# A change to a kernel

A Trainium2 kernel in Tile for eight cores. Each change is traced through the code before it is run; then its result is given, and at the end why.

## The inputs

From the reference program:

~~~python
kernel_name = 'mk_conv_attn_hybrid_d2_conv_nchw128_38bfab'
~~~

The reference program's inputs, by name, type and shape, before any split over the cores:

~~~text
x: bfloat16 [32, 128, 32, 32]
L0_conv_gamma: bfloat16 [128]
L0_conv_beta: bfloat16 [128]
L0_conv_w_in: bfloat16 [256, 128]
L0_conv_b_in: bfloat16 [256]
L0_conv_w_ih: bfloat16 [512, 256]
L0_conv_b_ih: bfloat16 [512]
L0_conv_w_hh: bfloat16 [512, 512]
L0_conv_b_hh: bfloat16 [512]
L0_conv_w_out: bfloat16 [128, 512]
L0_conv_b_out: bfloat16 [128]
L1_attn_Wq: bfloat16 [128, 128]
L1_attn_bq: bfloat16 [128]
L1_attn_Wk: bfloat16 [128, 128]
L1_attn_bk: bfloat16 [128]
L1_attn_Wv: bfloat16 [128, 128]
L1_attn_bv: bfloat16 [128]
L1_attn_Wo: bfloat16 [128, 128]
L1_attn_bo: bfloat16 [128]
L1_attn_Ws: bfloat16 [128, 1]
L1_attn_bs: bfloat16 [1]
L1_ffn_gate_w: bfloat16 [64, 128]
L1_ffn_gate_b: bfloat16 [64]
L1_ffn_weight1: bfloat16 [64, 129, 512]
L1_ffn_weight2: bfloat16 [64, 513, 128]
~~~

## The kernel

This version passes the check below. Parts that the changes do not touch are left out, as marked.

~~~python
import numpy as np
import ml_dtypes
from concourse import mybir
import concourse.bass as bass
import concourse.tile as tile
from concourse.kernels.custom_comms.mesh import tile_mesh_allgather_device, tile_mesh_alltoall_device
F32 = mybir.dt.float32
BF = mybir.dt.bfloat16
F16 = mybir.dt.float16
I32 = mybir.dt.int32
AF = mybir.ActivationFunctionType
OP = mybir.AluOpType
AX = mybir.AxisListType
PE = mybir.EngineType.PE
ACT = mybir.EngineType.Activation
NCORES = 8
NB = 4
S = 1024
SEG = 16
L = S // SEG
WU = 36
NCOL = SEG * NB
GR = 8
CC = GR * NCOL
SW = 32
SWU = 96
NIT = 13
NEG = -1.0e30
CLAMP = -1.0e29
DECAY = float(np.exp(np.float32(-0.1)))
GROUPS = [list(range(8))]
ORD = [(0, 0), (1, 1), (1, 0), (0, 2), (1, 2), (2, 0), (0, 1), (0, 3),
       (1, 3), (2, 2), (2, 1), (2, 3), (3, 0), (3, 1), (3, 3), (3, 2)]
LAST = {m: [o for o in ORD if o[0] == m][-1] for m in range(4)}
def input_shard_spec():
    c8 = ("core_a", "core_b", "hbm")
    return {"x": (c8, None, None, None),
            "L1_ffn_weight1": (c8, None, None),
            "L1_ffn_weight2": (c8, None, None)}
def _consts():
# ... lines 41 to 56 left out
    perm = np.zeros((3, 128, 128), np.float32)
    dmask = np.zeros((128, 32), np.float32)
    idx = {}
    for b in range(NB):
        for w in range(32):
            idx[(b, w)] = b * 32 + w
    for (b, w), p in idx.items():
        dmask[p, w] = 1.0
        for j in range(3):
            if w - 1 - j >= 0:
                perm[j, idx[(b, w - 1 - j)], p] = 1.0
    return g, np.concatenate([m0, m1, m2], axis=1), grow.reshape(128, 256), perm, dmask
def kernel(tc, ins, outs):
    nc = tc.nc
    out = outs[0]
    g_np, mask_np, grow_np, perm_np, dmask_np = _consts()
    g_t = nc.inline_tensor(g_np, name="cst_g")
    mask_t = nc.inline_tensor(mask_np.astype(ml_dtypes.bfloat16), name="cst_mask")
    grow_t = nc.inline_tensor(grow_np.astype(ml_dtypes.bfloat16), name="cst_grow")
    perm_t = nc.inline_tensor(perm_np, name="cst_perm")
    dmask_t = nc.inline_tensor(dmask_np, name="cst_dmask")
    id_bf_t = nc.inline_tensor(np.eye(128, dtype=ml_dtypes.bfloat16), name="cst_idb")
    id_h_t = nc.inline_tensor(np.eye(128, dtype=np.float16), name="cst_idh")
    with tc.sbuf_pool(name="keep", bufs=1) as kp:
        _body(tc, nc, ins, out, kp, g_t, mask_t, grow_t, id_bf_t, id_h_t, perm_t, dmask_t)
def _col(ap):
    return ap.rearrange("(p o) -> p o", o=1)
def _rowv(ap):
    return ap.rearrange("(o f) -> o f", o=1)
def _body(tc, nc, ins, out, kp, g_t, mask_t, grow_t, id_bf_t, id_h_t, perm_t, dmask_t):
    V, A, G, T = nc.vector, nc.scalar, nc.gpsimd, nc.tensor
    X = kp.tile([128, NB, S], BF, name="X")
# ... lines 89 to 91 left out
    idb = kp.tile([128, 128], BF, name="idb")
    idh = kp.tile([128, 128], F16, name="idh")
    nc.scalar.dma_start(out=idb[:], in_=id_bf_t[:, :])
    nc.scalar.dma_start(out=idh[:], in_=id_h_t[:, :])
    def colv(name, key=None):
        t = kp.tile([128, 1], F32, name=name + "_c")
        nc.gpsimd.dma_start(out=t[:], in_=_col(ins[key or name]))
        return t
    gamma, beta = colv("L0_conv_gamma"), colv("L0_conv_beta")
    bq, bk = colv("L1_attn_bq"), colv("L1_attn_bk")
    bob_r = kp.tile([2, 128], BF, name="bob_r")
    nc.gpsimd.dma_start(out=bob_r[0:1, :], in_=_rowv(ins["L0_conv_b_out"]))
    nc.gpsimd.dma_start(out=bob_r[1:2, :], in_=_rowv(ins["L1_attn_bo"]))
    WsB = kp.tile([128, 128], F32, name="WsB")
    wsum = kp.tile([128, 1], F32, name="wsum")
    bs_c = kp.tile([128, 1], F32, name="bs_c")
    perm = kp.tile([128, 3, 128], F32, name="perm")
    nc.gpsimd.dma_start(out=perm[:], in_=perm_t[:, :, :].rearrange("j p q -> p j q"))
    dmask = kp.tile([128, 32], F32, name="dmask")
    nc.gpsimd.dma_start(out=dmask[:], in_=dmask_t[:, :])
    b_in = kp.tile([128, 2], F32, name="b_in")
    nc.gpsimd.dma_start(out=b_in[:], in_=ins["L0_conv_b_in"].rearrange("(m p) -> p m", p=128))
    bh2 = kp.tile([128, 2, 4], F32, name="bh2")
    nc.gpsimd.dma_start(out=bh2[:, 0, :], in_=ins["L0_conv_b_ih"].rearrange("(m p) -> p m", p=128))
    nc.gpsimd.dma_start(out=bh2[:, 1, :], in_=ins["L0_conv_b_hh"].rearrange("(m p) -> p m", p=128))
    bh = kp.tile([128, 4], F32, name="bh")
    V.tensor_tensor(bh[:], bh2[:, 0, :], bh2[:, 1, :], OP.add)
    ws_r = kp.tile([1, 129], BF, name="ws_r")
    nc.gpsimd.dma_start(out=ws_r[:, 0:128], in_=ins["L1_attn_Ws"].rearrange("p o -> o p"))
    nc.gpsimd.dma_start(out=ws_r[:, 128:129], in_=_col(ins["L1_attn_bs"]))
    bv_c = kp.tile([128, 1], BF, name="bv_c")
    nc.gpsimd.dma_start(out=bv_c[:], in_=_col(ins["L1_attn_bv"]))
    Wq = kp.tile([128, 128], BF, name="Wq")
    Wk = kp.tile([128, 128], BF, name="Wk")
    nc.gpsimd.dma_start(out=Wq[:], in_=ins["L1_attn_Wq"][:, :])
    nc.gpsimd.dma_start(out=Wk[:], in_=ins["L1_attn_Wk"][:, :])
    maskc = kp.tile([128, 640], BF, name="maskc")
    nc.gpsimd.dma_start(out=maskc[:], in_=mask_t[:, :])
    grow0 = kp.tile([128, 8, 32], BF, name="grow0")
    nc.gpsimd.dma_start(out=grow0[:], in_=grow_t[:, :].rearrange("p (n s) -> p n s", s=32))
    bqs = kp.tile([128, 1], F32, name="bqs")
    V.tensor_scalar(bqs[:], bq[:], float(1.0 / np.sqrt(128.0)), None, OP.mult)
    ones_bf = kp.tile([128, 128], BF, name="ones_bf")
    V.memset(ones_bf[:], 1.0)
    inv128 = kp.tile([128, 128], BF, name="inv128")
    V.memset(inv128[:], 1.0 / 128.0)
    WinT = kp.tile([128, 256], BF, name="WinT")
    WihT = kp.tile([128, 2, 512], BF, name="WihT")
    WhhT = kp.tile([128, 4, 512], BF, name="WhhT")
    WoutT = kp.tile([128, 4, 128], BF, name="WoutT")
    gwz = kp.tile([128, 2, 128], BF, name="gwz")
    Wvo = kp.tile([128, 128], F16, name="Wvo")
    bvo = kp.tile([1, 128], BF, name="bvo")
    b1T = kp.tile([128, 4, 8], F32, name="b1T")
    b2T = kp.tile([128, 8], F32, name="b2T")
    Acoef = kp.tile([128, NB], F32, name="Acoef")
    Bcoef = kp.tile([128, NB], F32, name="Bcoef")
    with tc.sbuf_pool(name="hd", bufs=1) as hp, tc.psum_pool(name="hps", bufs=1) as pp:
        Gm = hp.tile([128, 128], F32, name="Gm")
        nc.scalar.dma_start(out=Gm[:], in_=g_t[:, :])
        w_hh = hp.tile([128, 4, 512], BF, name="w_hh")
        nc.scalar.dma_start(out=w_hh[:], in_=ins["L0_conv_w_hh"].rearrange("(m p) k -> p m k", p=128))
        w_ih = hp.tile([128, 4, 256], BF, name="w_ih")
        nc.scalar.dma_start(out=w_ih[:], in_=ins["L0_conv_w_ih"].rearrange("(m p) k -> p m k", p=128))
        w_in = hp.tile([128, 2, 128], BF, name="w_in")
        nc.scalar.dma_start(out=w_in[:], in_=ins["L0_conv_w_in"].rearrange("(m p) k -> p m k", p=128))
        w_out = hp.tile([128, 512], BF, name="w_out")
        nc.scalar.dma_start(out=w_out[:], in_=ins["L0_conv_w_out"][:, :])
        Wv = hp.tile([128, 128], BF, name="Wv")
        nc.scalar.dma_start(out=Wv[:], in_=ins["L1_attn_Wv"][:, :])
        Wo = hp.tile([128, 128], BF, name="Wo")
        nc.scalar.dma_start(out=Wo[:], in_=ins["L1_attn_Wo"][:, :])
        gw = hp.tile([64, 128], BF, name="gw")
        nc.scalar.dma_start(out=gw[:], in_=ins["L1_ffn_gate_w"][:, :])
        b1r = hp.tile([8, 512], BF, name="b1r")
        nc.scalar.dma_start(out=b1r[:], in_=ins["L1_ffn_weight1"][:, 128, :])
        b2r = hp.tile([8, 128], BF, name="b2r")
        nc.scalar.dma_start(out=b2r[:], in_=ins["L1_ffn_weight2"][:, 512, :])
        st = hp.tile([128, NB, 2, 6], F32, name="st")
        mv = hp.tile([128, NB, 2], F32, name="mv")
        q2 = hp.tile([128, NB, 2], F32, name="q2")
# ... lines 173 to 180 left out
        gps = pp.tile([128, NB, 2], F32, name="gps")
        T.matmul(gps[:].rearrange("p a b -> p (a b)"), lhsT=Gm[:], rhs=q2[:].rearrange("p a b -> p (a b)"), start=True, stop=True)
        gs = hp.tile([128, NB, 2], F32, name="gs")
        V.tensor_copy(gs[:], gps[:])
        tmp = hp.tile([128, NB], F32, name="tmp")
        r = hp.tile([128, NB], F32, name="r")
        epsc = kp.tile([128, 1], F32, name="epsc")
# ... lines 188 to 192 left out
        dm = hp.tile([128, NB], F32, name="dm")
        V.tensor_tensor(dm[:], m_, gs[:, :, 0], OP.subtract)
        V.tensor_tensor(dm[:], dm[:], r[:], OP.mult)
        e2 = hp.tile([128, NB], F32, name="e2")
        V.tensor_tensor(e2[:], v_, r[:], OP.mult)
        V.tensor_tensor(e2[:], e2[:], r[:], OP.mult)
        t2 = hp.tile([128, NB], F32, name="t2")
        V.tensor_tensor(t2[:], dm[:], dm[:], OP.mult)
        V.tensor_tensor(e2[:], e2[:], t2[:], OP.add)
        mine = hp.tile([128, 2], F32, name="mine")
        every = hp.tile([128, 8, 2], F32, name="every")
# ... lines 204 to 209 left out
        bnst = hp.tile([128, 2], F32, name="bnst")
        V.tensor_reduce(bnst[:], every[:].rearrange("p r f -> p f r"), AX.X, OP.add)
        V.tensor_scalar(bnst[:], bnst[:], 1.0 / 32.0, None, OP.mult)
        bv2 = hp.tile([128, 1], F32, name="bv2")
# ... lines 214 to 220 left out
        c0 = hp.tile([128, 1], F32, name="c0")
# ... lines 222 to 224 left out
        ptp = [pp.tile([128, 8, 128], BF, name=f"ptp{i}") for i in range(2)]
# ... lines 226 to 244 left out
        wsp = pp.tile([128, 129], F32, name="wsp")
        T.matmul(wsp[:], lhsT=ones_bf[0:1, 0:128], rhs=ws_r[:], start=True, stop=True)
        V.tensor_copy(WsB[:], wsp[:, 0:128])
        V.tensor_copy(bs_c[:], wsp[:, 128:129])
        V.tensor_reduce(wsum[:], WsB[:], AX.X, OP.add)
        wvt = hp.tile([128, 128], BF, name="wvt")
        pt = pp.tile([128, 8, 128], BF, name="ptx")
# ... lines 252 to 262 left out
        pvo = pp.tile([128, 2, 128], F32, name="pvo")
# ... lines 264 to 267 left out
    NT = NB * 8
    L16 = kp.tile([128, NB, S], F16, name="L16")
    QT = kp.tile([128, NB, S], F16, name="QT")
    KT = kp.tile([128, NB, S], F16, name="KT")
    TT = kp.tile([128, NT, 128], F32, name="TT")
    W1 = kp.tile([128, 8, 512], BF, name="W1")
    nc.gpsimd.dma_start(out=W1[:], in_=ins["L1_ffn_weight1"][:, 0:128, :].rearrange("e d h -> d e h"))
    W2 = kp.tile([128, 8, 4, 128], BF, name="W2")
    for j in range(4):
        nc.gpsimd.dma_start(out=W2[:, :, j, :], in_=ins["L1_ffn_weight2"][:, j * 128:(j + 1) * 128, :].rearrange("e p o -> p e o"))
    MV = kp.tile([128, 32, 2], F32, name="MV")
    RS = kp.tile([128, 32], F32, name="RS")
    NMR = kp.tile([128, 32], F32, name="NMR")
    CW = kp.tile([128, 32], F32, name="CW")
    SCALE = float(1.0 / np.sqrt(128.0))
    def seg_view(ap):
        return ap.rearrange("p b t -> p (b t)").rearrange("p (q t) -> p t q", t=L)
    def rsqrt_newton(dst, src, n, pool):
        v = pool.tile([128, n], F32, name="nw_v")
        y = pool.tile([128, n], F32, name="nw_y")
        a = pool.tile([128, n], F32, name="nw_a")
        V.tensor_scalar(v[:], src, 1e-5, None, OP.add)
        V.tensor_single_scalar(y[:].bitcast(I32), v[:].bitcast(I32), 1, OP.logical_shift_right)
        V.tensor_scalar(y[:].bitcast(I32), y[:].bitcast(I32), -1.0, float(0x5F3759DF), OP.mult, OP.add)
        for i in range(3):
            V.tensor_tensor(a[:], y[:], y[:], OP.mult)
            V.scalar_tensor_tensor(a[:], a[:], -0.5, v[:], OP.mult, OP.mult)
            V.scalar_tensor_tensor(dst if i == 2 else y[:], a[:], 1.5, y[:], OP.add, OP.mult)
    NS = WU + L
    with tc.sbuf_pool(name="rn", bufs=1) as rp:
        Hb = rp.tile([128, 4, NB, S], F16, name="Hb")
        inp = rp.tile([128, 2, L, NCOL], F16, name="inp")
        biasT = rp.tile([128, 4, 512], F32, name="biasT")
        for m in range(4):
            V.tensor_copy(biasT[:, m, :], bh[:, m:m + 1].to_broadcast([128, 512]))
        hz = rp.tile([128, 4, NB, SEG], F16, name="hz")
        G.memset(hz[:], 0.0)
        with tc.psum_pool(name="xgp", bufs=1) as xp, tc.psum_pool(name="wps", bufs=2) as wp, \
                tc.psum_pool(name="tpp", bufs=1) as tpp, tc.sbuf_pool(name="cw", bufs=2) as cw, \
                tc.sbuf_pool(name="hwp", bufs=6) as hwp:
            xb = [xp.tile([128, 512], F32, name=f"xb{i}") for i in range(5)]
            bank = {}
# ... lines 310 to 312 left out
            for c in range(NS // 2):
# ... lines 314 to 317 left out
                for mm in range(4):
                    bank[(mm, c)] = (xb[cur_bank[mm]], (c - start_of[mm]) * 2 * NCOL, c == start_of[mm])
            st8 = {}
            def grp_xn(g):
                xn = cw.tile([128, GR, NB, SEG], F16, name="xn")
                xv = seg_view(X[:])
                for b in range(NB):
                    G.tensor_scalar(xn[:, :, b, :], xv[:, g * GR:(g + 1) * GR, b * SEG:(b + 1) * SEG],
                                    Acoef[:, b:b + 1], Bcoef[:, b:b + 1], OP.mult, OP.add)
                st8[g] = xn
            def grp_z(g, k):
                zp = wp.tile([128, 512], F32, name="w")
                T.matmul(zp[:], lhsT=WinT[:, k * 128:(k + 1) * 128], rhs=st8[g][:].rearrange("p t b s -> p (t b s)"), start=True, stop=True)
                th = cw.tile([128, 512], F32, name="th")
                A.activation(th[:], zp[:], AF.Tanh, bias=b_in[:, k:k + 1])
                V.scalar_tensor_tensor(inp[:, k, g * GR:(g + 1) * GR, :].rearrange("p t q -> p (t q)"), zp[:], b_in[:, k:k + 1], th[:], OP.add, OP.subtract)
            def refill(c):
                for m in range(4):
                    bt, _, fresh = bank[(m, c)]
                    if fresh:
                        V.tensor_copy(bt[:], biasT[:, m, :])
            def xg(c, i):
                m, k = (c + 1 + i // 2) % 4, i % 2
                bt, col, _ = bank[(m, c)]
                t = (2 * c - WU) % L
                T.matmul(bt[:, col:col + 2 * NCOL], lhsT=WihT[:, k, m * 128:(m + 1) * 128],
                         rhs=inp[:, k, t:t + 2, :].rearrange("p t q -> p (t q)"), start=False, stop=False, skip_group_check=True)
            ln = {}
            def ln_mm(i):
                if i % 4 == 0:
                    ln["o"] = wp.tile([128, 512], F32, name="w")
                o = ln["o"][:, (i % 4) * 128:(i % 4 + 1) * 128]
                T.matmul(o, lhsT=X[:].rearrange("p b t -> p (b t)")[:, i::32], rhs=idb[:], start=(i % 4 == 0), stop=False, skip_group_check=True)
                T.matmul(o, lhsT=ones_bf[0:1, 0:128], rhs=bob_r[0:1, :], start=False, stop=False, skip_group_check=True)
                for k in range(4):
                    T.matmul(o, lhsT=Hb[:, k].rearrange("p b t -> p (b t)")[:, i::32], rhs=WoutT[:, k, :], start=False, stop=(k == 3), skip_group_check=True)
            def ln_stat(g):
                o = ln["o"]
                ln["ot"] = o
                for u in range(4):
                    i = g * 4 + u
                    sb = cw.tile([128, 6], F32, name="sb")
                    V.bn_stats(sb[:], o[:, u * 128:(u + 1) * 128])
                    V.bn_aggr(MV[:, i, :], sb[:])
                sl = slice(g * 4, g * 4 + 4)
                rsqrt_newton(RS[:, sl], MV[:, sl, 1], 4, cw)
                V.scalar_tensor_tensor(NMR[:, sl], MV[:, sl, 0], -1.0, RS[:, sl], OP.mult, OP.mult)
                for u in range(4):
                    i = g * 4 + u
                    jk = cw.tile([128, 128], F32, name="jk")
                    V.tensor_tensor_reduce(jk[:], o[:, u * 128:(u + 1) * 128], WsB[:], 1.0, 0.0, OP.mult, OP.add, CW[:, i:i + 1])
            def ln_l(g):
                o = ln["ot"]
                lt = cw.tile([128, 4, 128], F16, name="lt")
                for u in range(4):
                    i = g * 4 + u
                    A.activation(lt[:, u, :], o[:, u * 128:(u + 1) * 128], AF.Identity, bias=NMR[:, i:i + 1], scale=RS[:, i:i + 1])
                ln["lt"] = lt
            def ln_tr(g):
                pt = tpp.tile([128, 4, 128], F16, name="pt")
                for u in range(4):
                    T.transpose(pt[:, u, :], ln["lt"][:, u, :], idh[:])
                lv = L16[:].rearrange("p b (w t) -> p t (b w)", t=32)
                V.tensor_copy(lv[:, g * 4:(g + 1) * 4, :], pt[:])
            need = {}
            order = [(L - WU) // GR + j for j in range((WU + GR - 1) // GR + 1)]
            order = [g % 8 for g in range((L - WU) // GR, (L - WU) // GR + 8)]
            first = GR - (L - WU) % GR
            with tc.manual_schedule(engines={PE, ACT}):
                for j in range(2):
                    grp_xn(order[j])
                    grp_z(order[j], 0)
                    grp_z(order[j], 1)
                for x in xb:
                    T.matmul(x[:], lhsT=idh[:], rhs=idh[:, 0:1].to_broadcast([128, 512]), start=True, stop=False, skip_group_check=True)
                refill(0)
                for i in range(8):
                    xg(0, i)
                hprev = None
                for n in range(NS):
                    t = n - WU
                    c = n // 2
                    hw = hwp.tile([128, 4, NB, SEG], F16, name="hw") if t != -1 else hz
                    for (m, k) in ORD:
# ... lines 402 to 406 left out
                        if LAST[m] == (m, k):
                            if t == -1:
                                A.activation(hz[:, m, :, 1:], ps.rearrange("p (b s) -> p b s", s=SEG)[:, :, 0:SEG - 1], AF.Tanh)
                            else:
                                A.activation(hw[:, m].rearrange("p b s -> p (b s)"), ps, AF.Tanh)
                    hprev = (lambda hw: lambda k: hw[:, k].rearrange("p b s -> p (b s)"))(hw)
                    if t >= 0:
                        G.tensor_copy(Hb[:].rearrange("p k b t -> p (k b t)").rearrange("p (x t) -> p t x", t=L)[:, t, :],
                                      hw[:].rearrange("p k b s -> p (k b s)"))
# ... lines 416 to 420 left out
                    for j in range(2, 8):
                        at = first + (j - 1) * GR - 12
                        if n == at:
                            grp_xn(order[j])
                        if n in (at + 2, at + 4):
                            grp_z(order[j], (n - at - 2) // 2)
                    if t >= 33:
                        i = t - 33
                        ln_mm(i)
                        if i % 4 == 3:
                            ln_stat(i // 4)
                        if i >= 6 and i % 4 == 2:
                            ln_l(i // 4 - 1)
                        if i >= 8 and i % 4 == 0:
                            ln_tr(i // 4 - 2)
                ln_mm(31)
                ln_stat(7)
                ln_tr(6)
                ln_l(7)
                ln_tr(7)
        with tc.psum_pool(name="qps", bufs=3) as wp, tc.psum_pool(name="pps", bufs=1) as pp, tc.sbuf_pool(name="sp", bufs=1) as sp:
            cwin = sp.tile([128, 128], F32, name="cwin")
            cm = cwin[:, SWU:]
            V.scalar_tensor_tensor(cm, MV[:, :, 0], wsum[:], CW[:], OP.mult, OP.subtract)
            V.tensor_tensor(cm, cm, RS[:], OP.mult)
            V.tensor_scalar(cm, cm, -1.0, bs_c[:], OP.mult, OP.add)
            cp = pp.tile([128, 3, 32], F32, name="cp")
            for j in range(3):
                T.matmul(cp[:, 2 - j, :], lhsT=perm[:, j, :], rhs=cm, start=(j == 0), stop=True, skip_group_check=True)
            V.tensor_copy(cwin[:, 0:SWU], cp[:].rearrange("p j t -> p (j t)"))
            keep = sp.tile([128, 129], F32, name="keepm")
            V.memset(keep[:], DECAY)
            V.memset(keep[:, 0:1], 0.0)
            mem = sp.tile([128, 128], F32, name="mem")
            for it in range(NIT):
                V.tensor_tensor_scan(mem[:], keep[:, 0:128], cwin[:], 0.0, OP.mult, OP.add)
                if it < NIT - 1:
                    V.tensor_scalar(keep[:, 1:129], mem[:], 1.0, DECAY, OP.is_lt, OP.mult)
            ind = sp.tile([128, 32], BF, name="ind")
            V.tensor_scalar(ind[:], mem[:, SWU:], 1.0, None, OP.is_ge)
            indall = kp.tile([128, 8, 32], BF, name="indall")
            with tc.collective(replica_groups=GROUPS, shared_outs=[indall[:]], sems=1) as cc:
                (recv,) = cc.sems
                inc = cc.remote_dma_broadcast_einops(indall[:], ind[:], remote_sem=recv, repeat="R p f -> S p R f")
                cc.wait_inc(recv, inc, acquire=[indall[:]])
            for b in range(NB):
                for h in range(2):
                    sl = slice(h * 512, (h + 1) * 512)
                    qp = wp.tile([128, 512], F32, name="w")
                    T.matmul(qp[:], lhsT=Wq[:], rhs=L16[:, b, sl], start=True, stop=True)
                    A.activation(QT[:, b, sl], qp[:], AF.Identity, bias=bqs[:], scale=SCALE)
                    qp = wp.tile([128, 512], F32, name="w")
                    T.matmul(qp[:], lhsT=Wk[:], rhs=L16[:, b, sl], start=True, stop=True)
                    A.activation(KT[:, b, sl], qp[:], AF.Identity, bias=bk[:])
            for b in range(NB):
                for h in range(2):
                    op = wp.tile([128, 512], F32, name="w")
                    for u in range(4):
                        n = h * 4 + u
                        o = op[:, u * 128:(u + 1) * 128]
                        T.matmul(o, lhsT=X[:, b, n * 128:(n + 1) * 128], rhs=idb[:], start=(u == 0), stop=False, skip_group_check=True)
                        T.matmul(o, lhsT=ones_bf[0:2, 0:128], rhs=bob_r[:], start=False, stop=False, skip_group_check=True)
                        for k in range(4):
                            T.matmul(o, lhsT=Hb[:, k, b, n * 128:(n + 1) * 128], rhs=WoutT[:, k, :],
                                     start=False, stop=(k == 3), skip_group_check=True)
                    A.activation(TT[:, b * 8 + h * 4:b * 8 + h * 4 + 4, :].rearrange("p n c -> p (n c)"), op[:], AF.Copy)
    with tc.sbuf_pool(name="tl", bufs=1) as tp:
        with tc.psum_pool(name="tps", bufs=3) as wp, tc.psum_pool(name="tpt", bufs=2) as wt, tc.psum_pool(name="tpo", bufs=2) as wo, \
                tc.sbuf_pool(name="aw", bufs=3) as aw, tc.sbuf_pool(name="a1", bufs=1) as a1:
            KG = a1.tile([128, NB, 32], F16, name="KG")
            LG = a1.tile([128, NB, 32], F16, name="LG")
# ... lines 492 to 497 left out
            Vt = a1.tile([128, NT, 128], F16, name="Vt")
            VG = a1.tile([32, NB, 128], F16, name="VG")
            for b in range(NB):
                for h in range(2):
                    vp = wp.tile([128, 512], F32, name="w")
# ... lines 503 to 507 left out
                vp = wp.tile([128, 512], F32, name="w")
# ... lines 509 to 511 left out
            isum = a1.tile([128, 32], F32, name="isum")
            V.tensor_reduce(isum[:], indall[:].rearrange("p r t -> p t r"), AX.X, OP.add)
            iex = a1.tile([128, 32, 32], BF, name="iex")
            V.tensor_tensor(iex[:], isum[:].unsqueeze(1).to_broadcast([128, 32, 32]),
                            dmask[:].unsqueeze(2).to_broadcast([128, 32, 32]), OP.mult)
            brow = a1.tile([128, S], BF, name="brow")
            for hf in range(2):
                cp = wp.tile([128, 512], F32, name="w")
                T.matmul(cp[:], lhsT=ones_bf[:], rhs=iex[:, hf * 16:(hf + 1) * 16, :].rearrange("p g t -> p (g t)"), start=True, stop=True)
                V.tensor_scalar(brow[:, hf * 512:(hf + 1) * 512], cp[:], 0.5, NEG, OP.is_lt, OP.mult)
            Mn = a1.tile([128, 8, 288], BF, name="Mn")
            bb8 = brow[:].rearrange("p (n k) -> p n k", k=128)
# ... lines 524 to 530 left out
            for n in range(8):
                for b in range(NB):
# ... lines 533 to 536 left out
                    sp = wp.tile([128, 512], F32, name="w")
                    T.matmul(sp[:, c0:256], lhsT=qt, rhs=KT[:, b, (n + 1 - nk) * 128:(n + 1) * 128], start=True, stop=False, skip_group_check=True)
                    T.matmul(sp[:, 256:288], lhsT=qt, rhs=KG[:, b, :], start=False, stop=True, skip_group_check=True)
                    sc = aw.tile([128, 288], F32, name="sc")
                    ml = aw.tile([128, 1], F32, name="ml")
                    V.tensor_tensor_reduce(sc[:, c0:], sp[:, c0:288], Mn[:, n, c0:], 1.0, CLAMP, OP.add, OP.max, ml[:])
                    nm = aw.tile([128, 1], F32, name="nm")
                    G.tensor_scalar(nm[:], ml[:], -1.0, None, OP.mult)
                    p = aw.tile([128, 288], F16, name="p")
                    ls = aw.tile([128, 1], F32, name="ls")
                    A.activation(p[:, c0:], sc[:, c0:], AF.Exp, bias=nm[:], accum_out=ls[:])
                    ptp = wt.tile([128, 3, 128], F16, name="wt")
# ... lines 549 to 551 left out
                    pt = aw.tile([128, 3, 128], F16, name="pt")
                    A.activation(pt[:, 2 - nk:2, :], ptp[:, 2 - nk:2, :], AF.Copy)
                    V.tensor_copy(pt[0:32, 2, :], ptp[0:32, 2, :])
                    op = wo.tile([128, 512], F32, name="wo")
# ... lines 556 to 558 left out
                    rl = aw.tile([128, 1], F32, name="rl")
# ... lines 560 to 562 left out
        with tc.sbuf_pool(name="f1", bufs=1) as f1, tc.sbuf_pool(name="fw", bufs=2) as fw:
            UT = f1.tile([128, NB, S], F16, name="UT")
            UK = f1.tile([128, NT, 128], F16, name="UK")
            E = [f1.tile([128, S], F32, name=f"E{p}") for p in range(2)]
            Sel = [f1.tile([128, S], F16, name=f"Sel{p}") for p in range(2)]
            SelT = [f1.tile([128, 8, 128], F16, name=f"SelT{p}") for p in range(2)]
            rs = [f1.tile([128, 1], F32, name=f"rs{p}") for p in range(2)]
            with tc.psum_pool(name="fps", bufs=3) as wp, tc.psum_pool(name="lgp", bufs=1) as lgp:
                for b in range(NB):
                    mv = fw.tile([128, 8, 2], F32, name="mv")
                    r2 = fw.tile([128, 8], F32, name="r2")
                    n2 = fw.tile([128, 8], F32, name="n2")
                    for n in range(8):
                        sb = fw.tile([128, 6], F32, name="sb")
# ... lines 577 to 582 left out
                    tp8 = wp.tile([128, 8, 128], F16, name="wt")
# ... lines 584 to 586 left out
                for p in range(2):
                    lg = lgp.tile([128, S], F32, name="lg")
# ... lines 589 to 592 left out
                    m8 = fw.tile([128, 8], F32, name="m8")
                    V.max(m8[:], lg[:])
                    nm = fw.tile([128, 1], F32, name="nm")
                    V.tensor_scalar(nm[:], m8[:, 0:1], -1.0, None, OP.mult)
                    sm = fw.tile([128, 1], F32, name="sm")
                    A.activation(E[p][:], lg[:], AF.Exp, bias=nm[:], accum_out=sm[:])
                    V.reciprocal(rs[p][:], sm[:])
                    e8 = fw.tile([128, 8], F32, name="e8")
                    V.max(e8[:], E[p][:])
                    R = fw.tile([128, S], F32, name="R")
                    V.match_replace(R[:], e8[:], E[p][:], 0.0)
                    V.tensor_tensor(Sel[p][:], E[p][:], R[:], OP.subtract)
                    dg = fw.tile([128, 128], F16, name="dg")
                    V.tensor_scalar(dg[:], idh[:], rs[p][:], None, OP.mult)
                    for h in range(2):
                        sp = wp.tile([128, 512], F32, name="w")
# ... lines 609 to 612 left out
            with tc.psum_pool(name="mps", bufs=1) as mp_, tc.psum_pool(name="mp2", bufs=1) as wp:
                pl = mp_.tile([128, NB, 64], F32, name="pl")
# ... lines 615 to 618 left out
                PL = f1.tile([128, 8, 8, NB], F16, name="PL")
                V.tensor_copy(PL[:].rearrange("p o e b -> p b (o e)"), pl[:])
                PX = kp.tile([128, 8, 32], F16, name="PX")
                tile_mesh_alltoall_device(tc, PX[:], PL[:].rearrange("p o e b -> p o (e b)"), replica_groups=GROUPS)
                PXv = PX[:].rearrange("p r (e b) -> p r e b", b=NB)
                HG = f1.tile([128, 4, 8, 32], F16, name="HG")
                hp = mp_.tile([128, 4, 8, 32], F32, name="hp")
# ... lines 626 to 629 left out
                hb = f1.tile([128, 4, 8, 32], F32, name="hb")
# ... lines 631 to 633 left out
                op = mp_.tile([128, 8, 32], F32, name="op")
# ... lines 635 to 638 left out
                OE = f1.tile([128, 8, 8, NB], F16, name="OE")
                V.tensor_tensor(OE[:].rearrange("p r e b -> p e r b"), op[:].rearrange("p e (r b) -> p e r b", b=NB),
                                b2T[:].unsqueeze(2).unsqueeze(3).to_broadcast([128, 8, 8, NB]), OP.add)
                OX = kp.tile([128, 8, 32], F16, name="OX")
                tile_mesh_alltoall_device(tc, OX[:], OE[:].rearrange("p r e b -> p r (e b)"), replica_groups=GROUPS)
                OT = f1.tile([128, NB, 64], F16, name="OT")
                V.tensor_copy(OT[:], OX[:].rearrange("p o (e b) -> p b (o e)", b=NB))
                OZ = f1.tile([128, NB, 128], F16, name="OZ")
                G.memset(OZ[:], 0.0)
                FO = f1.tile([128, NB, S], BF, name="FO")
                for p in range(2):
                    tpx = wp.tile([128, 128], F16, name="wt")
# ... lines 651 to 654 left out
                    for bb in range(2):
                        b = 2 * p + bb
                        for h in range(2):
                            fp = wp.tile([128, 512], F32, name="w")
# ... lines 659 to 662 left out
                            y = fw.tile([128, 4, 128], BF, name="y")
                            i0 = b * 8 + h * 4
                            V.tensor_tensor(y[:], fp[:].rearrange("p (n c) -> p n c", c=128), TT[:, i0:i0 + 4, :], OP.add)
                            yt = wp.tile([128, 4, 128], BF, name="yt")
# ... lines 667 to 669 left out
                ag = nc.dram_tensor("ag_out", [8 * 128, NB * S], BF)
                sd_ = nc.dram_tensor("ag_in", [128, NB * S], BF)
# ... lines 672 to 679 left out
~~~

## The check

Each version is built for the chip and then run in the instruction-level simulator with its race detector on. The run must end, and the outputs must be finite and agree with the reference within bounds. A version can fail by a data race, a semaphore race, a deadlock, NaN or inf, wrong values, a read of memory that it has not written, or a refusal by the build. The simulator fills memory that was never written with NaN and refuses most reads of bytes that still belong to an earlier tile. Tile gives a tile its slot at its first write; tiles of one tag take their slots in the order in which the code first writes them, while other ready work may be reordered; a deadlock over slots is found when the kernel is built.

## Change 1, to the kernel above

~~~diff
--- before.py
+++ after.py
@@ -22,7 +22,6 @@
 NCOL = SEG * NB
 GR = 8
 CC = GR * NCOL
-SW = 32
 SWU = 96
 NIT = 13
 NEG = -1.0e30
@@ -54,17 +53,15 @@
                 grow[:, n, gi] = 0.0
         if n > 1:
             grow[:, n, 16:19] = 0.0
-    perm = np.zeros((3, 128, 128), np.float32)
-    dmask = np.zeros((128, 32), np.float32)
-    idx = {}
+    perm = np.zeros((128, 6, 64), np.float32)
+    dmask = np.zeros((64, 16), np.float32)
     for b in range(NB):
-        for w in range(32):
-            idx[(b, w)] = b * 32 + w
-    for (b, w), p in idx.items():
-        dmask[p, w] = 1.0
-        for j in range(3):
-            if w - 1 - j >= 0:
-                perm[j, idx[(b, w - 1 - j)], p] = 1.0
+        for sg in range(SEG):
+            dmask[b * SEG + sg, sg] = 1.0
+            for j in range(3):
+                for par in range(2):
+                    if sg - j >= 0:
+                        perm[par * 64 + b * SEG + sg - j, j * 2 + par, b * SEG + sg] = 1.0
     return g, np.concatenate([m0, m1, m2], axis=1), grow.reshape(128, 256), perm, dmask
 def kernel(tc, ins, outs):
     nc = tc.nc
@@ -105,9 +102,9 @@
     WsB = kp.tile([128, 128], F32, name="WsB")
     wsum = kp.tile([128, 1], F32, name="wsum")
     bs_c = kp.tile([128, 1], F32, name="bs_c")
-    perm = kp.tile([128, 3, 128], F32, name="perm")
-    nc.gpsimd.dma_start(out=perm[:], in_=perm_t[:, :, :].rearrange("j p q -> p j q"))
-    dmask = kp.tile([128, 32], F32, name="dmask")
+    perm = kp.tile([128, 6, 64], F32, name="perm")
+    nc.gpsimd.dma_start(out=perm[:], in_=perm_t[:, :, :])
+    dmask = kp.tile([64, 16], F32, name="dmask")
     nc.gpsimd.dma_start(out=dmask[:], in_=dmask_t[:, :])
     b_in = kp.tile([128, 2], F32, name="b_in")
     nc.gpsimd.dma_start(out=b_in[:], in_=ins["L0_conv_b_in"].rearrange("(m p) -> p m", p=128))
@@ -275,6 +272,7 @@
     W2 = kp.tile([128, 8, 4, 128], BF, name="W2")
     for j in range(4):
         nc.gpsimd.dma_start(out=W2[:, :, j, :], in_=ins["L1_ffn_weight2"][:, j * 128:(j + 1) * 128, :].rearrange("e p o -> p e o"))
+    ttd = nc.dram_tensor("tt_scratch", [NB * S, 128], F32)
     MV = kp.tile([128, 32, 2], F32, name="MV")
     RS = kp.tile([128, 32], F32, name="RS")
     NMR = kp.tile([128, 32], F32, name="NMR")
@@ -295,14 +293,14 @@
             V.scalar_tensor_tensor(dst if i == 2 else y[:], a[:], 1.5, y[:], OP.add, OP.mult)
     NS = WU + L
     with tc.sbuf_pool(name="rn", bufs=1) as rp:
-        Hb = rp.tile([128, 4, NB, S], F16, name="Hb")
+        H = rp.tile([128, 4, L, NCOL], F16, name="H")
         inp = rp.tile([128, 2, L, NCOL], F16, name="inp")
         biasT = rp.tile([128, 4, 512], F32, name="biasT")
         for m in range(4):
             V.tensor_copy(biasT[:, m, :], bh[:, m:m + 1].to_broadcast([128, 512]))
         hz = rp.tile([128, 4, NB, SEG], F16, name="hz")
         G.memset(hz[:], 0.0)
-        with tc.psum_pool(name="xgp", bufs=1) as xp, tc.psum_pool(name="wps", bufs=2) as wp, \
+        with tc.psum_pool(name="xgp", bufs=1) as xp, tc.psum_pool(name="wps", bufs=1) as wp, \
                 tc.psum_pool(name="tpp", bufs=1) as tpp, tc.sbuf_pool(name="cw", bufs=2) as cw, \
                 tc.sbuf_pool(name="hwp", bufs=6) as hwp:
             xb = [xp.tile([128, 512], F32, name=f"xb{i}") for i in range(5)]
@@ -317,20 +315,27 @@
                     start_of[m] = c
                 for mm in range(4):
                     bank[(mm, c)] = (xb[cur_bank[mm]], (c - start_of[mm]) * 2 * NCOL, c == start_of[mm])
-            st8 = {}
+            xns, ths = {}, {}
+            zb = wp.tile([128, 4, 128], F32, name="zb")
+            ob = wp.tile([128, 4, 128], F32, name="ob")
+            order = [(2 * c - WU) % L for c in range(L // 2)]
             def grp_xn(g):
-                xn = cw.tile([128, GR, NB, SEG], F16, name="xn")
+                xn = cw.tile([128, GR, NB, SEG], F16, name="xn", bufs=3)
                 xv = seg_view(X[:])
                 for b in range(NB):
                     G.tensor_scalar(xn[:, :, b, :], xv[:, g * GR:(g + 1) * GR, b * SEG:(b + 1) * SEG],
                                     Acoef[:, b:b + 1], Bcoef[:, b:b + 1], OP.mult, OP.add)
-                st8[g] = xn
-            def grp_z(g, k):
-                zp = wp.tile([128, 512], F32, name="w")
-                T.matmul(zp[:], lhsT=WinT[:, k * 128:(k + 1) * 128], rhs=st8[g][:].rearrange("p t b s -> p (t b s)"), start=True, stop=True)
-                th = cw.tile([128, 512], F32, name="th")
-                A.activation(th[:], zp[:], AF.Tanh, bias=b_in[:, k:k + 1])
-                V.scalar_tensor_tensor(inp[:, k, g * GR:(g + 1) * GR, :].rearrange("p t q -> p (t q)"), zp[:], b_in[:, k:k + 1], th[:], OP.add, OP.subtract)
+                xns[g] = xn
+            def z_mm(c, k):
+                t = order[c]
+                T.matmul(zb[:, (2 * c + k) % 4, :], lhsT=WinT[:, k * 128:(k + 1) * 128],
+                         rhs=xns[t // GR][:, t % GR:t % GR + 2].rearrange("p t b s -> p (t b s)"), start=True, stop=True, skip_group_check=True)
+            def z_act(c, k):
+                t = order[c]
+                z = zb[:, (2 * c + k) % 4, :]
+                th = cw.tile([128, 128], F32, name="th", bufs=3)
+                A.activation(th[:], z, AF.Tanh, bias=b_in[:, k:k + 1])
+                V.scalar_tensor_tensor(inp[:, k, t:t + 2, :].rearrange("p t q -> p (t q)"), z, b_in[:, k:k + 1], th[:], OP.add, OP.subtract)
             def refill(c):
                 for m in range(4):
                     bt, _, fresh = bank[(m, c)]
@@ -343,51 +348,69 @@
                 T.matmul(bt[:, col:col + 2 * NCOL], lhsT=WihT[:, k, m * 128:(m + 1) * 128],
                          rhs=inp[:, k, t:t + 2, :].rearrange("p t q -> p (t q)"), start=False, stop=False, skip_group_check=True)
             ln = {}
-            def ln_mm(i):
-                if i % 4 == 0:
-                    ln["o"] = wp.tile([128, 512], F32, name="w")
-                o = ln["o"][:, (i % 4) * 128:(i % 4 + 1) * 128]
-                T.matmul(o, lhsT=X[:].rearrange("p b t -> p (b t)")[:, i::32], rhs=idb[:], start=(i % 4 == 0), stop=False, skip_group_check=True)
-                T.matmul(o, lhsT=ones_bf[0:1, 0:128], rhs=bob_r[0:1, :], start=False, stop=False, skip_group_check=True)
-                for k in range(4):
-                    T.matmul(o, lhsT=Hb[:, k].rearrange("p b t -> p (b t)")[:, i::32], rhs=WoutT[:, k, :], start=False, stop=(k == 3), skip_group_check=True)
-            def ln_stat(g):
-                o = ln["o"]
-                ln["ot"] = o
-                for u in range(4):
-                    i = g * 4 + u
-                    sb = cw.tile([128, 6], F32, name="sb")
-                    V.bn_stats(sb[:], o[:, u * 128:(u + 1) * 128])
-                    V.bn_aggr(MV[:, i, :], sb[:])
+            XT = X[:].rearrange("p b (s t) -> p t (b s)", t=L)
+            def ln_x(j):
+                xp_ = cw.tile([128, 2, NCOL], BF, name="xq", bufs=3)
+                G.tensor_copy(xp_[:], XT[:, 2 * j:2 * j + 2, :])
+                ln[("x", j)] = xp_
+            def ln_mm(j, part):
+                o = ob[:, j % 4, :]
+                hv = lambda k: H[:, k, 2 * j:2 * j + 2, :].rearrange("p t q -> p (t q)")
+                if part == 0:
+                    T.matmul(o, lhsT=ln[("x", j)][:].rearrange("p t q -> p (t q)"), rhs=idb[:], start=True, stop=False, skip_group_check=True)
+                    T.matmul(o, lhsT=ones_bf[0:1, 0:128], rhs=bob_r[0:1, :], start=False, stop=False, skip_group_check=True)
+                    T.matmul(o, lhsT=hv(0), rhs=WoutT[:, 0, :], start=False, stop=False, skip_group_check=True)
+                else:
+                    for k in range(1, 4):
+                        T.matmul(o, lhsT=hv(k), rhs=WoutT[:, k, :], start=False, stop=(k == 3), skip_group_check=True)
+            def ln_cp(j):
+                g = j // 4
+                if j % 4 == 0:
+                    ln[g] = cw.tile([128, 4, 128], F32, name="tq", bufs=3)
+                tq = ln[g][:, j % 4, :]
+                A.activation(tq, ob[:, j % 4, :], AF.Copy)
+                sb = cw.tile([128, 6], F32, name="sb")
+                V.bn_stats(sb[:], tq)
+                V.bn_aggr(MV[:, j, :], sb[:])
+                jk = cw.tile([128, 128], F32, name="jk")
+                V.tensor_tensor_reduce(jk[:], tq, WsB[:], 1.0, 0.0, OP.mult, OP.add, CW[:, j:j + 1])
+            def ln_l(g):
                 sl = slice(g * 4, g * 4 + 4)
                 rsqrt_newton(RS[:, sl], MV[:, sl, 1], 4, cw)
                 V.scalar_tensor_tensor(NMR[:, sl], MV[:, sl, 0], -1.0, RS[:, sl], OP.mult, OP.mult)
-                for u in range(4):
-                    i = g * 4 + u
-                    jk = cw.tile([128, 128], F32, name="jk")
-                    V.tensor_tensor_reduce(jk[:], o[:, u * 128:(u + 1) * 128], WsB[:], 1.0, 0.0, OP.mult, OP.add, CW[:, i:i + 1])
-            def ln_l(g):
-                o = ln["ot"]
                 lt = cw.tile([128, 4, 128], F16, name="lt")
                 for u in range(4):
                     i = g * 4 + u
-                    A.activation(lt[:, u, :], o[:, u * 128:(u + 1) * 128], AF.Identity, bias=NMR[:, i:i + 1], scale=RS[:, i:i + 1])
-                ln["lt"] = lt
+                    G.tensor_scalar(lt[:, u, :], ln[g][:, u, :], RS[:, i:i + 1], NMR[:, i:i + 1], OP.mult, OP.add)
+                ln[("l", g)] = lt
+                tv = ttd[:, :].rearrange("(q t) c -> q t c", t=L)
+                for par in range(2):
+                    nc.sync.dma_start(out=tv[:, g * 8 + par:g * 8 + 8:2, :], in_=ln[g][par * 64:par * 64 + 64, :, :])
             def ln_tr(g):
                 pt = tpp.tile([128, 4, 128], F16, name="pt")
                 for u in range(4):
-                    T.transpose(pt[:, u, :], ln["lt"][:, u, :], idh[:])
-                lv = L16[:].rearrange("p b (w t) -> p t (b w)", t=32)
-                V.tensor_copy(lv[:, g * 4:(g + 1) * 4, :], pt[:])
-            need = {}
-            order = [(L - WU) // GR + j for j in range((WU + GR - 1) // GR + 1)]
-            order = [g % 8 for g in range((L - WU) // GR, (L - WU) // GR + 8)]
-            first = GR - (L - WU) % GR
+                    T.transpose(pt[:, u, :], ln[("l", g)][:, u, :], idh[:])
+                V.tensor_copy(seg_view(L16[:])[:, g * 8:g * 8 + 8, :], pt[:].rearrange("p u (r q) -> p (u r) q", r=2))
+            def ln_work(t):
+                j = (t - 2) // 2
+                if t >= 0 and t % 2 == 0 and t // 2 < 32:
+                    ln_x(t // 2)
+                if t >= 2 and j < 32:
+                    ln_mm(j, t % 2)
+                if t >= 4 and t % 2 == 0 and j - 1 < 32:
+                    ln_cp(j - 1)
+                if t >= 11 and (t - 11) % 8 == 0 and (t - 11) // 8 < 8:
+                    ln_l((t - 11) // 8)
+                if t >= 16 and t % 8 == 0 and t // 8 - 2 < 8:
+                    ln_tr(t // 8 - 2)
             with tc.manual_schedule(engines={PE, ACT}):
-                for j in range(2):
-                    grp_xn(order[j])
-                    grp_z(order[j], 0)
-                    grp_z(order[j], 1)
+                gorder = [(((L - WU) // GR) + j) % 8 for j in range(8)]
+                grp_xn(gorder[0])
+                grp_xn(gorder[1])
+                for c in range(2):
+                    for k in range(2):
+                        z_mm(c, k)
+                        z_act(c, k)
                 for x in xb:
                     T.matmul(x[:], lhsT=idh[:], rhs=idh[:, 0:1].to_broadcast([128, 512]), start=True, stop=False, skip_group_check=True)
                 refill(0)
@@ -397,7 +420,7 @@
                 for n in range(NS):
                     t = n - WU
                     c = n // 2
-                    hw = hwp.tile([128, 4, NB, SEG], F16, name="hw") if t != -1 else hz
+                    hw = hwp.tile([128, 4, NCOL], F16, name="hw") if t < -1 else None
                     for (m, k) in ORD:
                         bt, col, _ = bank[(m, c)]
                         ps = bt[:, col + (n % 2) * NCOL:col + (n % 2 + 1) * NCOL]
@@ -407,62 +430,59 @@
                         if LAST[m] == (m, k):
                             if t == -1:
                                 A.activation(hz[:, m, :, 1:], ps.rearrange("p (b s) -> p b s", s=SEG)[:, :, 0:SEG - 1], AF.Tanh)
+                            elif t < 0:
+                                A.activation(hw[:, m, :], ps, AF.Tanh)
                             else:
-                                A.activation(hw[:, m].rearrange("p b s -> p (b s)"), ps, AF.Tanh)
-                    hprev = (lambda hw: lambda k: hw[:, k].rearrange("p b s -> p (b s)"))(hw)
-                    if t >= 0:
-                        G.tensor_copy(Hb[:].rearrange("p k b t -> p (k b t)").rearrange("p (x t) -> p t x", t=L)[:, t, :],
-                                      hw[:].rearrange("p k b s -> p (k b s)"))
+                                A.activation(H[:, m, t, :], ps, AF.Tanh)
+                    if t < -1:
+                        hprev = (lambda hw: lambda k: hw[:, k, :])(hw)
+                    elif t == -1:
+                        hprev = lambda k: hz[:, k].rearrange("p b s -> p (b s)")
+                    else:
+                        hprev = (lambda t: lambda k: H[:, k, t, :])(t)
                     if c + 1 < NS // 2:
                         if n % 2 == 0:
                             refill(c + 1)
                         for i in range(4):
                             xg(c + 1, (n % 2) * 4 + i)
-                    for j in range(2, 8):
-                        at = first + (j - 1) * GR - 12
-                        if n == at:
-                            grp_xn(order[j])
-                        if n in (at + 2, at + 4):
-                            grp_z(order[j], (n - at - 2) // 2)
-                    if t >= 33:
-                        i = t - 33
-                        ln_mm(i)
-                        if i % 4 == 3:
-                            ln_stat(i // 4)
-                        if i >= 6 and i % 4 == 2:
-                            ln_l(i // 4 - 1)
-                        if i >= 8 and i % 4 == 0:
-                            ln_tr(i // 4 - 2)
-                ln_mm(31)
-                ln_stat(7)
-                ln_tr(6)
-                ln_l(7)
-                ln_tr(7)
+                    if n % 8 == 0 and n // 8 + 2 < 8:
+                        grp_xn(gorder[n // 8 + 2])
+                    if n > 0 and (n - 1) // 2 + 2 < L // 2:
+                        z_act((n - 1) // 2 + 2, (n - 1) % 2)
+                    if c + 2 < L // 2:
+                        z_mm(c + 2, n % 2)
+                    ln_work(t)
+                for t in range(L, L + 17):
+                    ln_work(t)
         with tc.psum_pool(name="qps", bufs=3) as wp, tc.psum_pool(name="pps", bufs=1) as pp, tc.sbuf_pool(name="sp", bufs=1) as sp:
-            cwin = sp.tile([128, 128], F32, name="cwin")
-            cm = cwin[:, SWU:]
-            V.scalar_tensor_tensor(cm, MV[:, :, 0], wsum[:], CW[:], OP.mult, OP.subtract)
-            V.tensor_tensor(cm, cm, RS[:], OP.mult)
-            V.tensor_scalar(cm, cm, -1.0, bs_c[:], OP.mult, OP.add)
-            cp = pp.tile([128, 3, 32], F32, name="cp")
+            cm = sp.tile([128, 32], F32, name="cm")
+            V.scalar_tensor_tensor(cm[:], MV[:, :, 0], wsum[:], CW[:], OP.mult, OP.subtract)
+            V.tensor_tensor(cm[:], cm[:], RS[:], OP.mult)
+            V.tensor_scalar(cm[:], cm[:], -1.0, bs_c[:], OP.mult, OP.add)
+            cp = pp.tile([64, 3, 32, 2], F32, name="cp")
             for j in range(3):
-                T.matmul(cp[:, 2 - j, :], lhsT=perm[:, j, :], rhs=cm, start=(j == 0), stop=True, skip_group_check=True)
-            V.tensor_copy(cwin[:, 0:SWU], cp[:].rearrange("p j t -> p (j t)"))
-            keep = sp.tile([128, 129], F32, name="keepm")
+                for par in range(2):
+                    T.matmul(cp[:, 2 - j, :, par], lhsT=perm[:, j * 2 + par, :], rhs=cm[:], start=(j + par == 0), stop=True, skip_group_check=True)
+            NW = SWU + L
+            cwin = sp.tile([64, NW], F32, name="cwin")
+            V.tensor_copy(cwin[:], cp[:].rearrange("p j t r -> p (j t r)")[:, 3 * L - NW:])
+            keep = sp.tile([64, NW + 1], F32, name="keepm")
             V.memset(keep[:], DECAY)
             V.memset(keep[:, 0:1], 0.0)
-            mem = sp.tile([128, 128], F32, name="mem")
+            mem = sp.tile([64, NW], F32, name="mem")
             for it in range(NIT):
-                V.tensor_tensor_scan(mem[:], keep[:, 0:128], cwin[:], 0.0, OP.mult, OP.add)
+                V.tensor_tensor_scan(mem[:], keep[:, 0:NW], cwin[:], 0.0, OP.mult, OP.add)
                 if it < NIT - 1:
-                    V.tensor_scalar(keep[:, 1:129], mem[:], 1.0, DECAY, OP.is_lt, OP.mult)
-            ind = sp.tile([128, 32], BF, name="ind")
+                    V.tensor_scalar(keep[:, 1:NW + 1], mem[:], 1.0, DECAY, OP.is_lt, OP.mult)
+            ind = sp.tile([64, L], BF, name="ind")
             V.tensor_scalar(ind[:], mem[:, SWU:], 1.0, None, OP.is_ge)
-            indall = kp.tile([128, 8, 32], BF, name="indall")
+            indall = kp.tile([64, 8, L], BF, name="indall")
             with tc.collective(replica_groups=GROUPS, shared_outs=[indall[:]], sems=1) as cc:
                 (recv,) = cc.sems
                 inc = cc.remote_dma_broadcast_einops(indall[:], ind[:], remote_sem=recv, repeat="R p f -> S p R f")
                 cc.wait_inc(recv, inc, acquire=[indall[:]])
+            for b in range(NB):
+                nc.sync.dma_start(out=TT[:, b * 8:(b + 1) * 8, :], in_=ttd[b * S:(b + 1) * S, :].rearrange("(n p) c -> p n c", p=128))
             for b in range(NB):
                 for h in range(2):
                     sl = slice(h * 512, (h + 1) * 512)
@@ -472,18 +492,6 @@
                     qp = wp.tile([128, 512], F32, name="w")
                     T.matmul(qp[:], lhsT=Wk[:], rhs=L16[:, b, sl], start=True, stop=True)
                     A.activation(KT[:, b, sl], qp[:], AF.Identity, bias=bk[:])
-            for b in range(NB):
-                for h in range(2):
-                    op = wp.tile([128, 512], F32, name="w")
-                    for u in range(4):
-                        n = h * 4 + u
-                        o = op[:, u * 128:(u + 1) * 128]
-                        T.matmul(o, lhsT=X[:, b, n * 128:(n + 1) * 128], rhs=idb[:], start=(u == 0), stop=False, skip_group_check=True)
-                        T.matmul(o, lhsT=ones_bf[0:2, 0:128], rhs=bob_r[:], start=False, stop=False, skip_group_check=True)
-                        for k in range(4):
-                            T.matmul(o, lhsT=Hb[:, k, b, n * 128:(n + 1) * 128], rhs=WoutT[:, k, :],
-                                     start=False, stop=(k == 3), skip_group_check=True)
-                    A.activation(TT[:, b * 8 + h * 4:b * 8 + h * 4 + 4, :].rearrange("p n c -> p (n c)"), op[:], AF.Copy)
     with tc.sbuf_pool(name="tl", bufs=1) as tp:
         with tc.psum_pool(name="tps", bufs=3) as wp, tc.psum_pool(name="tpt", bufs=2) as wt, tc.psum_pool(name="tpo", bufs=2) as wo, \
                 tc.sbuf_pool(name="aw", bufs=3) as aw, tc.sbuf_pool(name="a1", bufs=1) as a1:
@@ -509,15 +517,15 @@
                 T.matmul(vp[0:32, 0:128], lhsT=LG[:, b, :], rhs=Wvo[:], start=True, stop=False)
                 T.matmul(vp[0:32, 0:128], lhsT=ones_bf[0:1, 0:32], rhs=bvo[:], start=False, stop=True)
                 V.tensor_copy(VG[:, b, :], vp[0:32, 0:128])
-            isum = a1.tile([128, 32], F32, name="isum")
+            isum = a1.tile([64, L], F32, name="isum")
             V.tensor_reduce(isum[:], indall[:].rearrange("p r t -> p t r"), AX.X, OP.add)
-            iex = a1.tile([128, 32, 32], BF, name="iex")
-            V.tensor_tensor(iex[:], isum[:].unsqueeze(1).to_broadcast([128, 32, 32]),
-                            dmask[:].unsqueeze(2).to_broadcast([128, 32, 32]), OP.mult)
+            iex = a1.tile([64, 16, L], BF, name="iex")
+            V.tensor_tensor(iex[:], isum[:].unsqueeze(1).to_broadcast([64, 16, L]),
+                            dmask[:].unsqueeze(2).to_broadcast([64, 16, L]), OP.mult)
             brow = a1.tile([128, S], BF, name="brow")
             for hf in range(2):
                 cp = wp.tile([128, 512], F32, name="w")
-                T.matmul(cp[:], lhsT=ones_bf[:], rhs=iex[:, hf * 16:(hf + 1) * 16, :].rearrange("p g t -> p (g t)"), start=True, stop=True)
+                T.matmul(cp[:], lhsT=ones_bf[0:64, :], rhs=iex[:, hf * 8:(hf + 1) * 8, :].rearrange("p g t -> p (g t)"), start=True, stop=True)
                 V.tensor_scalar(brow[:, hf * 512:(hf + 1) * 512], cp[:], 0.5, NEG, OP.is_lt, OP.mult)
             Mn = a1.tile([128, 8, 288], BF, name="Mn")
             bb8 = brow[:].rearrange("p (n k) -> p n k", k=128)
~~~

### Trace

**Step 1: the hunks.**
- Constants and `_consts`: `SW` goes; `perm` becomes [128,6,64] and `dmask` [64,16]. Part of `_consts` is left out.
- `_body` head: the tiles and loads of `perm` and `dmask` follow. DRAM `ttd` [4096,128] F32 is new.
- `rn` pool: `Hb` becomes `H` [128,4,64,64] F16. Pool `wps` goes to bufs=1 and holds `zb` and `ob`.
- z path: `grp_z` splits into `z_mm(c,k)` and `z_act(c,k)`, per pair of time steps; tag `xn` has 3 slots.
- LN path: `ln_x`, `ln_mm(j,part)`, `ln_cp`, `ln_l`, `ln_tr` and `ln_work`; `ttd` is stored from `tq`.
- Loop: tanh goes straight into `H`; new calls for `grp_xn`, `z_act`, `z_mm`, `ln_work`; a tail of 17 steps.
- Spike scan: 64 partitions, NW = 160. `indall` is [64,8,64]. `TT` is loaded from `ttd`, and its matmuls go.
- Tail: `isum`, `iex` and the `brow` matmul use 64 partitions.

**Step 2: PSUM space.** `xb` takes 5 banks, `zb` 4·128·4 = 2048 bytes and so 1 bank, `ob` 1, and `pt` (1024 bytes, padded) 1. The total is 8 of 8. The later block has 3 + 1. It fits.

**Step 3: slots of `xn`.** `gorder` = 3,4,5,6,7,0,1,2. `order` = 28,30,32,...,62,0,...,26. Group 3 serves c=0,1 (t=28,30) and again c=30,31 (t=24,26), so its tile lives until n=59. Can the fourth tile, group 6 at n=8, find a slot? Group 4 serves c=2..5, and its last `z_mm` comes at n=7. Slots come from a free pool, so group 6 takes group 4's slot. Group 7 at n=16 needs group 5, whose c=9 ends at n=15. The two free slots then alternate to the end. There is no cycle under free-pool allocation.

**Step 4: z indices and order.** The prologue runs `z_mm` and `z_act` for c=0,1 and both k. In the loop, `z_mm(c + 2, n % 2)` issues (2,0) at n=0, (2,1) at n=1 and (3,0) at n=2. `z_act((n - 1) // 2 + 2, (n - 1) % 2)` issues (2,0) at n=1, (2,1) at n=2 and (3,0) at n=3. The last `z_mm` is (31,1) at n=59 and the last `z_act` is (31,1) at n=60. Each activation follows its matmul. The quarter `(2*c+k)%4` is reused only four products later. Every `start=True` clears the bank's bits but no data, and nothing accumulates in `zb`, so the values in `zb` stand.

**Step 5: who writes `inp` before `xg` reads it?** The body has this order: the ORD matmuls, then `refill` and `xg(c + 1, (n % 2) * 4 + i)`, then `grp_xn`, `z_act`, `z_mm`, `ln_work`. `xg` uses `k = i % 2`, so each set of four calls reads both k.
- n=0: c=0, `xg(1,0..3)` reads t=(2-36)%64=30 for k=0,1. The prologue wrote both.
- n=1: `xg(1,4..7)` reads the same data. Afterwards `z_act(2,0)` writes `inp[:,0,32:34,:]`.
- n=2: c=1, `xg(2,0..3)` reads t=(4-36)%64=32. `xg(2,1)` and `xg(2,3)` read `inp[:,1,32:34,:]`.

The only writer of `inp[:,1,32:34,:]` is the `scalar_tensor_tensor` in `z_act(2,1)`, which is called at n=2, after those `xg` calls. Does some earlier line fill it? `inp` is created in `rn` with no memset, and `grp_z`, which wrote 8 time steps at once, is gone. No other line writes `inp`.

**Step 6: could scheduling save it?** Dependencies are taken from the traced order. The read is traced first, so the later write gets a write-after-read edge and must wait for the read. PE is also under `manual_schedule`, so its order stays as written. The read before the write is certain.

**Step 7: middle and last trips.** In general `z_act(c,1)` falls at n=2c-2, and the first `xg(c,...)` also falls at n=2c-2, ahead of it. At c=16, n=30, `inp[:,1,60:62]` is unwritten. At c=31, n=60, `inp[:,1,26:28]` is unwritten. From c=32 the times repeat (28 first) and are written. The fault therefore occurs for c=2..31.

**Step 8: what the bytes hold.** `H` takes 4·64·64·2 = 32768 bytes and `inp` 16384. The bytes either were never written, and so are NaN, or belong to a tile of the closed `hd` pool. In both cases the PE operand is data this tile never wrote.

**Step 9: LN path.** `ln_mm(0,0)` at t=2 reads `H` at t=0,1, both done. `ln_mm(0,1)` runs at t=3, and `ln_cp(0)` at t=4 after it. No other start touches `ob` between the two parts. `ln_l(0)` at t=11 follows `ln_cp(3)` at t=10, and `ln_tr(0)` comes at t=16. The last are `ln_cp(31)` at t=66, `ln_l(7)` at t=67 and `ln_tr(7)` at t=72, all inside the tail to t=80. `G.tensor_scalar` reads `ln[g]` in SBUF, which is legal for GpSimd.

**Step 10: `ttd`.** Partitions par·64+q hold times 8g+2u+par, and the slice `g*8+par:g*8+8:2` has 4 times, so shapes match [64,4,128]. The content differs, though: the old `TT` used `ones_bf[0:2]` with both rows of `bob_r`, while `tq` has row 0 only. `L1_attn_bo` no longer reaches `TT` on any printed line. With a nonzero bias that would give wrong values, much later; the input values are not shown.

**Step 11: spike scan.** `cp` covers 192 columns and 768 bytes. One start clears the bank's bits, and the other five products overwrite disjoint columns. The slice from 192-160=32 gives 160 columns. For j=0, `perm` maps partition par·64+q to q, with column 2i+par equal to the time. The 64-partition operands of the `brow` matmul agree.

**Step 12: weighing.** The first fault is at n=2, where `xg(2,1)` reads a region of `inp` whose only writer follows it, on every schedule. The dropped bias comes later and depends on the inputs. The forecast is a failure by a read of unwritten memory. If the simulator let the bytes through as NaN, it would show as NaN instead.

Verdict before the run: it reads memory that it has not written, or goes out of bounds (chance of passing: 4 in 100).

### Result

The version read memory that it had not written, or went out of bounds.

~~~text
concourse.bass_interp.WorkerFailure: Worker process crashed during simulation: 1 (exit code 1), 2 (exit code 1), 3 (exit code 1), 4 (exit code 1), 5 (exit code 1), 6 (exit code 1), 7 (exit code 1), 8 (exit code 1)
Worker 1 raised RuntimeError: Attempt to read data for sbuf tensor inp_361 (id: 79) accessed memory that's uninitialized
(The other workers' errors are in this exception's `raised`, and on stderr.)
~~~

## Trying a fix

Step 5 found it: the message's uninitialized read of `inp_361` is likely `xg(2,1)` at n=2, ahead of `z_act(2,1)`. A repair must trace both halves one trip before use, keeping the lookahead. Step 10's dropped `L1_attn_bo` is restored in `TT`.

~~~diff
--- before.py
+++ after.py
@@ -412,4 +412,5 @@
                         z_mm(c, k)
                         z_act(c, k)
+                z_mm(2, 0)
                 for x in xb:
                     T.matmul(x[:], lhsT=idh[:], rhs=idh[:, 0:1].to_broadcast([128, 512]), start=True, stop=False, skip_group_check=True)
@@ -448,8 +449,8 @@
                     if n % 8 == 0 and n // 8 + 2 < 8:
                         grp_xn(gorder[n // 8 + 2])
-                    if n > 0 and (n - 1) // 2 + 2 < L // 2:
-                        z_act((n - 1) // 2 + 2, (n - 1) % 2)
                     if c + 2 < L // 2:
-                        z_mm(c + 2, n % 2)
+                        z_act(c + 2, n % 2)
+                    if (n + 5) // 2 < L // 2:
+                        z_mm((n + 5) // 2, (n + 1) % 2)
                     ln_work(t)
                 for t in range(L, L + 17):
@@ -482,6 +483,15 @@
                 inc = cc.remote_dma_broadcast_einops(indall[:], ind[:], remote_sem=recv, repeat="R p f -> S p R f")
                 cc.wait_inc(recv, inc, acquire=[indall[:]])
+            bsel = sp.tile([2, 128], BF, name="bsel")
+            V.memset(bsel[:], 1.0)
+            V.memset(bsel[0:1, :], 0.0)
+            bop = wp.tile([128, 512], F32, name="w")
+            T.matmul(bop[:, 0:128], lhsT=bsel[:], rhs=bob_r[:], start=True, stop=True)
+            bo_b = sp.tile([128, 128], F32, name="bo_b")
+            V.tensor_copy(bo_b[:], bop[:, 0:128])
             for b in range(NB):
                 nc.sync.dma_start(out=TT[:, b * 8:(b + 1) * 8, :], in_=ttd[b * S:(b + 1) * S, :].rearrange("(n p) c -> p n c", p=128))
+                V.tensor_tensor(TT[:, b * 8:(b + 1) * 8, :], TT[:, b * 8:(b + 1) * 8, :],
+                                bo_b[:].unsqueeze(1).to_broadcast([128, 8, 128]), OP.add)
             for b in range(NB):
                 for h in range(2):
~~~

`z_act(c,1)` now falls at n=2c-3, one trip before `xg(c,...)`. Its product falls at n=2c-4, and the last one, (31,1), at n=58. Group 4 still releases its `xn` slot before n=8. The bias uses an existing PSUM tag and 768 bytes more per partition at most. What remains is a hidden fault in the DRAM round trip through `ttd`, the 64-partition broadcast, or the longer scan with 13 iterations. A pass is more likely than not. Chance of passing: 77 in 100.

The patched version passed the check.

The run confirms that the patched version passes; it was not run on a chip. The patch cures the fault and keeps the split z path. Each `z_mm` from (2,0) on is traced one trip earlier than in the change, (2,0) itself in the prologue. "Must trace both halves one trip before use" is false: ahead of `xg` in the same trip suffices, and `z_act(c,0)` now comes two trips ahead. The bias hunk was not tested alone, so its need is not proven.

## Why change 1 failed

The deciding rule comes from the code and from how Tile orders accesses: the write of a region must be traced before its first read, since a write traced later waits for that read. The starting kernel had the same `xg`, but its prologue computed two whole groups (c=0 to 5, and c=30 and 31), and later groups came well ahead.

The second fault has its own rule: a value that takes over from an older one has to carry every term its readers need. The old `TT` had both rows of `bob_r`; `tq` has row 0 only.

A chip would be harmed by the first fault too: the matmuls would take leftover SBUF bytes as input (not run).

The trace in hindsight. Step 5 decided it, and steps 6 and 7 rightly closed reordering and gave n=2c-2 for both calls. These deciding steps hold.

The message confirms the tensor and the kind of fault. It calls the bytes uninitialized, which is step 8's first case: they were never written. The second fault, in step 10, is real in the code. The run of the failing version stopped before it could show, and whether it alone would fail is not run; the patched version restores the term. The simulator pass is consistent with the free-pool slots of step 3, whose `z_mm` trips now fall one earlier, and with the scan of step 11. Step 5's "No other line writes `inp`" also takes in a few left-out lines of the block; the message's uninitialized read of `inp` agrees with it.

To carry over. When a producer is split into smaller pieces and spread over a software-pipelined loop, compute, for every piece such as both values of k, the iteration of its write and of its first reader. The write must not come in a later iteration; if the two are equal, compare their places in the loop body.
